# A change to a kernel

A Trainium2 kernel in raw Bass. Each change is traced through the code before it is run; then its result is given, and at the end why.

## The inputs

The reference program's inputs, by name, type and shape:

~~~text
x: float32 [128, 64, 128]
adj: float32 [128, 64, 64]
L0_gnn_W: float32 [128, 128]
L0_gnn_b: float32 [128]
L0_gnn_gamma: float32 [128]
L0_gnn_beta: float32 [128]
L1_gnn_We1: float32 [256, 128]
L1_gnn_be1: float32 [128]
L1_gnn_ge: float32 [128]
L1_gnn_bge: float32 [128]
L1_gnn_We2: float32 [128, 128]
L1_gnn_be2: float32 [128]
L1_gnn_Wn1: float32 [256, 128]
L1_gnn_bn1: float32 [128]
L1_gnn_gn: float32 [128]
L1_gnn_bgn: float32 [128]
L1_gnn_Wn2: float32 [128, 128]
L1_gnn_bn2: float32 [128]
~~~

## The kernel

This version passes the check below. Parts that the changes do not touch are left out, as marked.

~~~python
from contextlib import ExitStack
import numpy as np
import concourse.bass as bass
from concourse import mybir
F32 = mybir.dt.float32
F32R = mybir.dt.float32r
ACT = mybir.ActivationFunctionType
ALU = mybir.AluOpType
AX = mybir.AxisListType
P = 128
NB = 128
N = 64
D = 128
GB = 4
NG = NB // GB
JH = 2
JW = N // JH
Q = P // JW
T = N // Q
GE = JH * GB * T
CH = 512
NC = NB * N // CH
PAIRS = CH // P
EPS0, EPS1 = 1e-3, 1e-5
C_ID, C_OFF, C_OFFE, C_CEN, C_BM, C_SEL = 0, 128, 256, 384, 512, 520
C_ALL = C_SEL + T * P
TB = 4
AW = N // TB
R_B, R_A, R_S, R_END = 0, 2 * JW, 2 * JW + 2 * AW, 2 * JW + 2 * AW + 4 * GB
CHUNKS = [(0, 3), (3, 3), (6, 3), (9, 3), (12, 2), (14, 2)]
CK = len(CHUNKS) * JH
LAG = 3
OPERAND, TURN = 1, 5
def constants():
# ... lines 35 to 40 left out
    q, jj = e // JW, e % JW
    for jh in range(JH):
        for g in range(GB):
            for t in range(T):
                c[:, C_OFFE + (jh * GB + g) * T + t] = Q * t + q != JW * jh + jj
    for part in range(4):
        for g in range(GB):
            c[R_S + GB * part + g, C_BM + 4 * (part % 2) + g] = 1
    sel = c[:, C_SEL:].reshape(P, T, P)
# ... lines 50 to 63 left out
def build(nc, x, adj, consts, w, out):
    with ExitStack() as ctx:
        def sb(name, shape, dt=F32):
            return ctx.enter_context(nc.sbuf_tensor(name, shape, dt))
        def sem(name):
            return ctx.enter_context(nc.semaphore(name))
        psum = ctx.enter_context(nc.psum_tensor("psum", [P, 8 * 512], F32))
        bank = [psum[:, 512 * i:512 * i + 512] for i in range(8)]
        x1T = sb("x1T", [P, NB * N])
        hT = sb("hT", [P, NB * N])
        wE = sb("wE", [P, NG * GE])
        rE = sb("rE", [P, NG * GE])
        cst = sb("cst", [P, C_SEL])
        wt = {n: sb(n, [P, D]) for n in ("W", "Wa", "Wb", "We2", "Wna", "Wnb", "Wn2", "Wag", "Wbg")}
# ... lines 78 to 80 left out
        cols = sb("cols", [P, 16])
        B0, GAM, BET, BE1, BN1, GN, BGN, BE1C, BN1C, EPSC, MEAN4 = 0, 1, 2, 3, 4, 5, 6, 7, 8, 9, 11
        bn2row = sb("bn2row", [1, D])
        be1row = sb("be1row", [1, D])
        ones = sb("ones", [P, D])
        ident = cst[:, C_ID:C_ID + P]
        pick = [sb(f"pick{i}", [P, T * P], F32R) for i in range(JH)]
        nodes = [sb(f"nodes{i}", [P, TB * GB * D], F32R) for i in range(JH)]
        big = sb("big", [P, 4 * 1536])
# ... lines 90 to 92 left out
        Xhi = [x2[:, 0:GB * D] for x2 in X2]
        Xlo = [x2[:, GB * D:2 * GB * D] for x2 in X2]
# ... lines 95 to 97 left out
        adM_d = nc.dram_tensor("adM_d", [NC, P, CH], F32, kind="Internal").ap()
        s_d = nc.dram_tensor("s_d", [NG, JH, 4, GB * T, P], F32, kind="Internal").ap()
        x_d = nc.dram_tensor("x_d", [NG, 2 * P, GB * D], F32, kind="Internal").ap()
# ... lines 101 to 103 left out
        with nc.Block() as block:
            @block.sync
            def _(sp):
                n = 0
                for dst, src in ([(cst[:], consts[:, 0:C_SEL]), (big[:, 0:T * P], consts[:, C_SEL:C_ALL]),
                                  (wt["W"][:], w["L0_gnn_W"]), (wt["Wa"][:], w["L1_gnn_We1"][0:D, :]),
                                  (wt["Wb"][:], w["L1_gnn_We1"][D:2 * D, :]), (wt["We2"][:], w["L1_gnn_We2"]),
                                  (wt["Wna"][:], w["L1_gnn_Wn1"][0:D, :]), (wt["Wnb"][:], w["L1_gnn_Wn1"][D:2 * D, :]),
                                  (wt["Wn2"][:], w["L1_gnn_Wn2"]),
                                  (ge_b[:], w["L1_gnn_ge"].partition_broadcast(P)),
                                  (bge_b[:], w["L1_gnn_bge"].partition_broadcast(P)),
                                  (be2_b[:], w["L1_gnn_be2"].partition_broadcast(P)),
                                  (bn2row[:], w["L1_gnn_bn2"].unsqueeze(0))]
                                 + [(cols[:, c:c + 1], w[name].unsqueeze(1)) for name, c in col_of.items()]):
                    sp.dma_start(dst, src).then_inc(w_in, 16)
                    n += 16
                assert n == 16 * 20
            @block.tensor
            def _(pe):
                pe.wait_ge(w_in, 320)
                pe.matmul(bank[0][:, 0:2], cst[:, C_CEN:C_CEN + P], cols[:, BE1:BE1 + 2], start=True, stop=True).then_inc(w_psum, 1)
                pe.wait_ge(w_cols, 1)
                pe.matmul(bank[1][0:1, 0:D], cols[:, BE1C:BE1C + 1], ident, start=True, stop=True).then_inc(w_psum, 1)
            @block.scalar
            def _(act):
                act.wait_ge(w_in, 320)
                for jh in range(JH):
                    act.copy(pick[jh][0:R_S, :], big[0:R_S, 0:T * P]).then_inc(w_done, 1)
            @block.vector
            def _(v):
# ... lines 134 to 139 left out
                for i, name in enumerate(("Wa", "Wb", "Wna", "Wnb")):
# ... lines 141 to 144 left out
                    v.wait_ge(w_ready, r + 2)
                    v.tensor_scalar(wt[name][:], wt[name][:], m, None, ALU.subtract).then_inc(w_ready, 1)
                    r += 3
                v.wait_ge(w_ready, r)
                v.tensor_tensor(wt["Wag"][:], wt["Wa"][:], ge_b[:], ALU.mult)
                v.tensor_tensor(wt["Wbg"][:], wt["Wb"][:], ge_b[:], ALU.mult)
                v.wait_ge(w_psum, 1)
                v.tensor_copy(cols[:, BE1C:BE1C + 2], bank[0][:, 0:2]).then_inc(w_cols, 1)
                v.wait_ge(w_psum, 2)
                v.tensor_tensor(be1row[:], bank[1][0:1, 0:D], ge_b[0:1, :], ALU.mult)
# ... lines 155 to 159 left out
                v.wait_ge(w_row, 2)
                v.tensor_tensor(lo, bge_b[rows, :], hi, ALU.subtract).then_inc(w_row, 1)
                for g in range(GB):
                    v.tensor_scalar(hi_g[:, D * g:D * g + D], hi, cst[rows, C_BM + g:C_BM + g + 1], None, ALU.mult).then_inc(w_row, 1)
                v.wait_ge(w_row, 3 + GB)
                for jh in range(JH):
# ... lines 166 to 168 left out
                            v.scalar_tensor_tensor(out=nodes[jh][rows, c0:c0 + D], in0=lo,
                                                   scalar=cst[rows, C_BM + 4 + g:C_BM + 5 + g],
                                                   in1=hi_g[:, D * g:D * g + D], op0=ALU.mult, op1=ALU.add)
        xin = [big[:, 0 + 512 * i:512 + 512 * i] for i in range(2)]
        adin = [big[:, 1024 + 512 * i:1536 + 512 * i] for i in range(2)]
        lin = [big[:, 2048 + 256 * i:2304 + 256 * i] for i in range(2)]
        adT = [big[:, 2560 + 512 * i:3072 + 512 * i] for i in range(2)]
        adM = [big[:, 3584 + 512 * i:4096 + 512 * i] for i in range(2)]
        yT = [big[:, 4608 + 512 * i:5120 + 512 * i] for i in range(2)]
        bn = wblk[:, 0:NB * 6]
        sc = Xf
        in0 = [sem(f"in0_{i}") for i in range(2)]
        z0, t_done, xT_done, adT_done, y_done, yT_done, h_done, hT_done, bn_done, adM_out = map(
            sem, ("z0", "t_done", "xT_done", "adT_done", "y_done", "yT_done", "h_done", "hT_done", "bn_done", "adM_out"))
        x_rows = x.rearrange("b n d -> (b n) d")
        with nc.Block() as block:
            @block.sync
            def _(sp):
                sp.wait_ge(z0, 1)
                for k in range(NC):
                    p = k % 2
                    if k >= 2:
                        sp.wait_ge(y_done, k - 1)
                    sp.dma_start(xin[p].rearrange("p (c d) -> p c d", d=D),
                                 x_rows[CH * k:CH * k + CH, :].rearrange("(c p) d -> p c d", p=P)).then_inc(in0[p], 16)
                    for b2 in range(2):
                        sp.dma_start(adin[p][N * b2:N * b2 + N, :].rearrange("p (c b j) -> p c b j", b=2, j=N)[:, :, b2, :],
                                     adj[8 * k:8 * k + 8].rearrange("(c b) i j -> b i c j", b=2)[b2]).then_inc(in0[p], 16)
                    for gg in range(2):
                        g0 = 8 * k + 4 * gg
                        for jh in range(JH):
                            sp.dma_start(lin[p][N * jh:N * jh + N, 128 * gg:128 * gg + 128].rearrange("p (q j) -> p q j", q=Q),
                                         adj[g0:g0 + GB].rearrange("g (t q) (h j) -> h (g t) q j", q=Q, h=JH)[jh]).then_inc(in0[p], 16)
            @block.tensor
            def _(pe):
                def turn(k):
                    p = k % 2
                    pe.wait_ge(in0[p], 112 * (k // 2 + 1))
                    if k >= 1:
                        pe.wait_ge(xT_done, k)
                        pe.wait_ge(adT_done, k)
                    for c in range(4):
                        pe.transpose(bank[0][:, 128 * c:128 * c + 128], xin[p][:, 128 * c:128 * c + 128], ident)
                        pe.transpose(bank[1][:, 128 * c:128 * c + 128], adin[p][:, 128 * c:128 * c + 128], ident)
                    for gg in range(2):
                        last = pe.transpose(bank[2][:, 128 * gg:128 * gg + 128], lin[p][:, 128 * gg:128 * gg + 128], ident)
                    last.then_inc(t_done, 1)
                def neighbours(k):
                    p = k % 2
                    pe.wait_ge(adT_done, k + 1)
                    if k >= 1:
                        pe.wait_ge(yT_done, k)
                    for c in range(4):
                        last = pe.matmul(bank[3][:, 128 * c:128 * c + 128], xin[p][:, 128 * c:128 * c + 128],
                                         adT[p][:, 128 * c:128 * c + 128], start=True, stop=True)
                    last.then_inc(y_done, 1)
                def product(k):
                    pe.wait_ge(yT_done, k + 1)
                    if k >= 1:
                        pe.wait_ge(hT_done, k)
                    pe.matmul(bank[4][:], wt["W"][:], yT[k % 2], start=True, stop=True).then_inc(h_done, 1)
                for k in range(NC + 2):
                    if k < NC:
                        turn(k)
                    if 1 <= k <= NC:
                        neighbours(k - 1)
                    if k >= 2:
                        product(k - 2)
            @block.scalar
            def _(act):
                for k in range(NC + 2):
                    if k < NC:
                        act.wait_ge(t_done, k + 1)
                        act.copy(x1T[:, CH * k:CH * k + CH], bank[0][:]).then_inc(xT_done, 1)
                    if 1 <= k <= NC:
                        act.wait_ge(y_done, k)
                        if k >= 3:
                            act.wait_ge(h_done, k - 2)
                        act.copy(yT[(k - 1) % 2], bank[3][:]).then_inc(yT_done, 1)
                    if k >= 2:
                        act.wait_ge(h_done, k - 1)
                        act.activation(hT[:, CH * (k - 2):CH * (k - 1)], bank[4][:], ACT.Identity,
                                       bias=cols[:, B0:B0 + 1]).then_inc(hT_done, 1)
            @block.vector
            def _(v):
                v.memset(adin[0], 0.0)
                v.memset(adin[1], 0.0).then_inc(z0, 1)
                for k in range(NC + 2):
                    p = k % 2
                    if k < NC:
                        v.wait_ge(t_done, k + 1)
                        if k >= 2:
                            v.wait_ge(y_done, k - 1)
                            v.wait_ge(adM_out, 16 * (k - 1))
                        v.tensor_copy(adT[p], bank[1][:])
                        v.tensor_tensor(adM[p].rearrange("p (c n) -> p c n", n=P), bank[1][:].rearrange("p (c n) -> p c n", n=P),
                                        cst[:, C_OFF:C_OFF + P].unsqueeze(1).broadcast_to([P, PAIRS, P]), ALU.mult)
                        v.tensor_tensor(wE[:, 256 * k:256 * k + 256].rearrange("p (c n) -> p c n", n=P),
                                        bank[2][:, 0:256].rearrange("p (c n) -> p c n", n=P),
                                        cst[:, C_OFFE:C_OFFE + P].unsqueeze(1).broadcast_to([P, 2, P]), ALU.mult).then_inc(adT_done, 1)
                    if k >= 2:
                        v.wait_ge(hT_done, k - 1)
                        for b in range(8 * (k - 2), 8 * (k - 1)):
                            last = v.bn_stats(bn[:, 6 * b:6 * b + 6], hT[:, N * b:N * b + N])
                        last.then_inc(bn_done, 1)
            @block.gpsimd
            def _(pool):
                for k in range(NC):
                    pool.wait_ge(adT_done, k + 1)
                    if k >= 1:
                        pool.wait_ge(adM_out, 16 * k)
                    pool.dma_start(adM_d[k], adM[k % 2]).then_inc(adM_out, 16)
                pool.wait_ge(adM_out, 16 * NC)
        a_dve, a_act, hn_done, s_done = map(sem, ("a_dve", "a_act", "hn_done", "s_done"))
        SW = 2048
        with nc.Block() as block:
            @block.vector
            def _(v):
                n = 0
                def then(ins):
                    nonlocal n
                    n += 1
                    ins.then_inc(a_dve, 1)
                    v.wait_ge(a_dve, n)
                st = bn.rearrange("p (b s) -> p b s", s=6)
                me, ve, mo, vo = (st[:, :, i] for i in (1, 2, 4, 5))
                mean, var, tmp = big[:, 0:128], big[:, 128:256], big[:, 256:384]
                scale, shift = sc[:, 0:128], sc[:, 128:256]
                then(v.tensor_tensor(mean, me, mo, ALU.add))
                then(v.tensor_tensor(tmp, me, mo, ALU.subtract))
                then(v.tensor_tensor(tmp, tmp, tmp, ALU.mult))
                then(v.tensor_tensor(var, ve, vo, ALU.add))
                then(v.tensor_scalar(var, var, 1.0 / N, None, ALU.mult))
                then(v.tensor_scalar(mean, mean, 0.5, None, ALU.mult))
                v.scalar_tensor_tensor(out=var, in0=tmp, scalar=0.25, in1=var, op0=ALU.mult, op1=ALU.add).then_inc(hn_done, 1)
                v.wait_ge(a_act, 1)
                then(v.reciprocal(scale, tmp))
                then(v.tensor_scalar(scale, scale, cols[:, GAM:GAM + 1], None, ALU.mult))
                then(v.tensor_tensor(tmp, mean, scale, ALU.mult))
                then(v.tensor_scalar(shift, tmp, -1.0, cols[:, BET:BET + 1], ALU.mult, ALU.add))
                nb = SW // N
                for k in range(NB * N // SW):
                    h = hT[:, SW * k:SW * k + SW].rearrange("p (b n) -> p b n", n=N)
                    then(v.tensor_tensor(h, h, scale[:, nb * k:nb * k + nb].unsqueeze(2).broadcast_to([P, nb, N]), ALU.mult))
                    v.tensor_tensor(h, h, shift[:, nb * k:nb * k + nb].unsqueeze(2).broadcast_to([P, nb, N]), ALU.add).then_inc(hn_done, 1)
                for k in range(NB * N // SW):
                    v.wait_ge(a_act, k + 2)
                    c = slice(SW * k, SW * k + SW)
                    v.tensor_tensor(x1T[:, c], x1T[:, c], hT[:, c], ALU.add).then_inc(s_done, 1)
                v.memset(wblk[:], 0.0)
                v.wait_ge(s_done, NB * N // SW)
            @block.scalar
            def _(act):
                act.wait_ge(hn_done, 1)
                act.activation(big[:, 256:384], big[:, 128:256], ACT.Sqrt, bias=cols[:, EPSC:EPSC + 1]).then_inc(a_act, 1)
                for k in range(NB * N // SW):
                    act.wait_ge(hn_done, k + 2)
                    c = slice(SW * k, SW * k + SW)
                    act.activation(hT[:, c], hT[:, c], ACT.Silu).then_inc(a_act, 1)
        AT = [big[:, 0 + 512 * i:512 + 512 * i] for i in range(2)]
        BT = [big[:, 1024 + 512 * i:1536 + 512 * i] for i in range(2)]
        A2 = [big[:, 2048 + 512 * i:2560 + 512 * i] for i in range(2)]
        B2 = [big[:, 3072 + 512 * i:3584 + 512 * i] for i in range(2)]
        ab_psum, ab_done, gram_done, var_done, gram_free = map(sem, ("ab_psum", "ab_done", "gram_done", "var_done", "gram_free"))
        with nc.Block() as block:
            @block.tensor
            def _(pe):
                def ab(k):
                    if k >= 1:
                        pe.wait_ge(ab_done, 4 * k)
                    pe.matmul(bank[0][:], wt["Wa"][:], x1T[:, CH * k:CH * k + CH], start=True, stop=True)
                    pe.matmul(bank[1][:], wt["Wb"][:], x1T[:, CH * k:CH * k + CH], start=True, stop=True).then_inc(ab_psum, 1)
                def gram(k):
                    p = k % 2
                    pe.wait_ge(ab_done, 4 * k + 4)
                    if k >= 2:
                        pe.wait_ge(var_done, k - 1)
                    for gg in range(2):
                        o = bank[2 + p][:, 128 * gg:128 * gg + 128]
                        view = lambda m: m[:, 256 * gg:256 * gg + 256].rearrange("p (g t q) -> p q g t", g=GB, q=Q)
                        for jh in range(JH):
                            for g in range(GB):
                                c0 = (jh * GB + g) * T
                                b0 = 256 * gg + N * g + JW * jh
                                for q in range(Q):
                                    pe.matmul(o[JW * q:JW * q + JW, c0:c0 + T], B2[p][:, b0:b0 + JW], ones[:, 0:T],
                                              start=(gg + jh + g == 0), stop=False, skip_group_check=True)
                        for q in range(Q):
                            pe.matmul(o[JW * q:JW * q + JW, :], ones[:, 0:JW],
                                      view(A2[p])[:, q].unsqueeze(1).broadcast_to([P, JH, GB, T]),
                                      start=False, stop=False, skip_group_check=True)
                        for jh in range(JH):
                            for g in range(GB):
                                for q in range(Q):
                                    c0 = (jh * GB + g) * T
                                    b0 = 256 * gg + N * g + JW * jh
                                    last = pe.matmul(o[JW * q:JW * q + JW, c0:c0 + T], BT[p][:, b0:b0 + JW],
                                                     view(AT[p])[:, q, g], start=False, stop=True, skip_group_check=True)
                    last.then_inc(gram_done, 1)
                for k in range(NC + 1):
                    if k < NC:
                        ab(k)
                    if k >= 1:
                        gram(k - 1)
            @block.scalar
            def _(act):
                for k in range(NC):
                    p = k % 2
                    act.wait_ge(ab_psum, k + 1)
                    if k >= 2:
                        act.wait_ge(gram_done, k - 1)
                    act.mul(AT[p], bank[0][:], 2.0).then_inc(ab_done, 1)
                    act.activation(A2[p], bank[0][:], ACT.Square).then_inc(ab_done, 1)
                    act.activation(BT[p], bank[1][:], ACT.Identity, bias=cols[:, BE1C:BE1C + 1]).then_inc(ab_done, 1)
                    act.activation(B2[p], bank[1][:], ACT.Square, bias=cols[:, BE1C:BE1C + 1]).then_inc(ab_done, 1)
            @block.vector
            def _(v):
                for k in range(NC):
                    v.wait_ge(gram_done, k + 1)
                    v.tensor_scalar(rE[:, 256 * k:256 * k + 256], bank[2 + k % 2][:, 0:256], 1.0 / D, 0.0,
                                    ALU.mult, ALU.max).then_inc(var_done, 1)
        sE = hT[:, 0:NG * GE]
        sq_done, st_psum, st_done, st_hi = map(sem, ("sq_done", "st_psum", "st_done", "st_hi"))
        s_out = [sem(f"s_out{i}") for i in range(2)]
        sHi, sLo = Xhi, Xlo
        with nc.Block() as block:
            @block.scalar
            def _(act):
                act.activation(sE, rE[:], ACT.Sqrt, bias=cols[:, EPSC + 1:EPSC + 2]).then_inc(sq_done, 1)
                for k in range(NG // 4):
                    act.wait_ge(st_psum, k + 1)
                    if k >= 2:
                        act.wait_ge(s_out[k % 2], 128 * (k // 2))
                    act.copy(sHi[k % 2], bank[k % 2][:]).then_inc(st_hi, 1)
            @block.vector
            def _(v):
                v.wait_ge(sq_done, 1)
                v.reciprocal(rE[:], sE)
                for k in range(NG // 4):
                    v.wait_ge(st_hi, k + 1)
                    v.tensor_tensor(sLo[k % 2], bank[k % 2][:], sHi[k % 2].bitcast(F32), ALU.subtract).then_inc(st_done, 1)
            @block.tensor
            def _(pe):
                pe.wait_ge(sq_done, 1)
                for k in range(NG // 4):
                    if k >= 2:
                        pe.wait_ge(st_done, k - 1)
                    for c in range(4):
                        last = pe.transpose(bank[k % 2][:, 128 * c:128 * c + 128], sE[:, 512 * k + 128 * c:512 * k + 128 * c + 128], ident)
                    last.then_inc(st_psum, 1)
            @block.sync
            def _(sp):
                for k in range(NG // 4):
                    sp.wait_ge(st_done, k + 1)
                    for part, src in enumerate((sHi[k % 2], sLo[k % 2])):
                        for jh in range(JH):
                            rows = src[GB * T * jh:GB * T * (jh + 1), :].bitcast(F32).rearrange("p (c e) -> p c e", e=P)
                            for twice in range(2):
                                sp.dma_start(s_d[4 * k:4 * k + 4, jh, 2 * part + twice].rearrange("c r e -> r c e"),
                                             rows).then_inc(s_out[k % 2], 16)
                for p in range(2):
                    sp.wait_ge(s_out[p], 128 * (NG // 8))
        gsT = hT
        z = [big[:, 1536 * i:1536 * i + 1536] for i in range(4)]
        hbuf = [psum[:, 1536 * i:1536 * i + 1536] for i in range(2)]
# ... lines 434 to 439 left out
        def chunk(c):
            return (c // len(CHUNKS),) + CHUNKS[c % len(CHUNKS)]
        with nc.Block() as block:
            @block.sync
            def _(sp):
                def load(g, par):
                    sp.wait_ge(x_lo, g + 1)
                    sp.dma_start(x_d[bass.ds(g, 1)].rearrange("o (p h) n -> (o p) h n", h=2),
                                 X2[par][:].bitcast(F32).rearrange("p (h n) -> p h n", h=2)).then_inc(x_out, 16)
                    sp.wait_ge(x_out, g * 16 + 16)
                    for jh in range(JH):
                        if not (isinstance(g, int) and g < 1):
                            sp.wait_ge(h_ready, g * CK + (CK // JH * (jh + 1) - CK))
                        b0 = P + 2 * JW * jh
                        sp.dma_start(nodes[jh][R_B:R_A, :].bitcast(F32).rearrange("p (b n) -> p b n", b=TB),
                                     x_d[bass.ds(g, 1), b0:b0 + 2 * JW].rearrange("o p n -> (o p) n")
                                     .unsqueeze(1).broadcast_to([2 * JW, TB, GB * D])).then_inc(op_in[jh], 16)
                        sp.dma_start(nodes[jh][R_A:R_S, :].bitcast(F32).rearrange("p (b n) -> p b n", b=TB),
                                     x_d[bass.ds(g, 1), 0:P].rearrange("o (b p) n -> (o p) b n", b=TB)).then_inc(op_in[jh], 16)
                        sp.dma_start(pick[jh][R_S:R_END, :].bitcast(F32),
                                     s_d[bass.ds(g, 1), jh].rearrange("o c (g t) e -> (o c g) (t e)", g=GB)).then_inc(op_in[jh], 16)
                load(0, 0)
                load(1, 1)
                with sp.Fori(0, NG // 2 - 1) as i:
                    load(i * 2 + 2, 0)
                    load(i * 2 + 3, 1)
            LOADS = 3 * 16
            @block.gpsimd
            def _(pool):
                def operand(g):
                    pool.wait_ge(x_psum, g)
                    pool.tensor_copy(x1s[:], x1T[:, bass.ds(g * (GB * N), GB * N)]).then_inc(x1s_ready, 1)
                    pool.wait_ge(x1s_ready, g + 1)
                def split(g, par):
                    pool.wait_ge(xf_ready, g + 1)
                    pool.tensor_tensor(Xlo[par], Xf[:], Xhi[par].bitcast(F32), ALU.subtract).then_inc(x_lo, 1)
                    pool.wait_ge(x_lo, g + 1)
                def weights(g, jh):
                    if not (isinstance(g, int) and g < 1):
                        pool.wait_ge(sum_done, g * CK + (CK // JH * (jh + 1) - CK))
                    half = GB * T * 32
                    for q in range(Q):
                        src = wE[JW * q:JW * q + JW, bass.ds(g * GE + GB * T * jh, GB * T)].rearrange("p (g h t) -> p g h t", g=GB, h=2)
                        whole = wblk[JW * q:JW * q + JW, half * jh:half * jh + half]
                        dst = bass.AP(whole.tensor, whole.offset + 8 * q,
                                      [list(whole.ap[0]), [T * 32, GB], [8 * 32, 2], [33, 8]])
                        pool.tensor_copy(dst, src).then_inc(w_blk, 1)
                        pool.wait_ge(w_blk, g * (2 * Q) + (Q * jh + q + 1))
                def group(g, par, last=False):
                    weights(g, 0)
                    if not last:
                        operand(g + 1)
                        split(g + 1, 1 - par)
                    weights(g, 1)
                operand(0)
                split(0, 0)
                group(0, 0)
                with pool.Fori(0, NG // 2 - 1) as i:
                    group(i * 2 + 1, 1)
                    group(i * 2 + 2, 0)
                group(NG - 1, 1, last=True)
# ... lines 501 to 544 left out
                def turn(g, last=False):
                    pe.wait_ge(gs_ready, g + 1)
                    if not last:
                        pe.wait_ge(xf_ready, g + 3)
                    for hf in range(2):
                        ins = pe.transpose(psT[:, P * hf:P * hf + P], gs[:, D * hf:D * hf + D], ident)
                    ins.then_inc(gsT_psum, 1)
# ... lines 552 to 573 left out
            def _(v):
                def group(g, par, half):
                    for c in range(CK):
                        jh, t0, nt = chunk(c)
                        k = g * CK + c
                        v.wait_ge(h_ready, k + 1)
                        if not (isinstance(k, int) and k < 4):
                            v.wait_ge(sum_done, k - 3)
                        r = rE[:, bass.ds(g * GE + GB * T * jh, GB * T)].rearrange("p (g t) -> p t g", t=T)[:, t0:t0 + nt, :]
                        v.tensor_tensor(z[c % 4][:, 0:GB * D * nt].rearrange("p (t g f) -> p t g f", g=GB, f=D),
                                        hbuf[c % 2][:, 0:GB * D * nt].rearrange("p (t g f) -> p t g f", g=GB, f=D),
                                        r.unsqueeze(3).broadcast_to([P, nt, GB, D]), ALU.mult).then_inc(z_ready, 1)
                steps(v, NG, group, 2, 0)
# ... lines 587 to 636 left out
            def _(sp):
                for k in range(NC):
                    if k >= 2:
                        sp.wait_ge(m_psum, k - 1)
                    sp.dma_start(adm[k % 2], adM_d[k]).then_inc(ad_in[k % 2], 16)
            @block.tensor
            def _(pe):
                def message(k):
                    pe.wait_ge(ad_in[k % 2], 16 * (k // 2 + 1))
                    if k >= 1:
                        pe.wait_ge(m_done, k)
                    pe.matmul(bank[0][:], wt["We2"][:], gsT[:, CH * k:CH * k + CH], start=True, stop=False)
                    pe.matmul(bank[0][:], be2_b[:], adm[k % 2], start=False, stop=True).then_inc(m_psum, 1)
                def hidden(k):
                    pe.wait_ge(m_done, k + 1)
                    if k >= 1:
                        pe.wait_ge(n_done, 2 * k)
                    pe.matmul(bank[1][:], wt["Wna"][:], x1T[:, CH * k:CH * k + CH], start=True, stop=False)
                    pe.matmul(bank[1][:], wt["Wnb"][:], msg[k % 2][:], start=False, stop=True).then_inc(n_psum, 1)
                def variance(k):
                    pe.wait_ge(n_done, 2 * k + 2)
                    if k >= 1:
                        pe.wait_ge(sd_done, k)
                    pe.matmul(bank[2][:], ones[:], sq[k % 2], start=True, stop=True).then_inc(v_psum, 1)
                for k in range(NC + 2):
                    if k < NC:
                        message(k)
                    if 1 <= k <= NC:
                        hidden(k - 1)
                    if k >= 2:
                        variance(k - 2)
            @block.scalar
            def _(act):
                for k in range(NC + 2):
                    if k < NC:
                        act.wait_ge(m_psum, k + 1)
                        if k >= 2:
                            act.wait_ge(n_psum, k - 1)
                        act.copy(msg[k % 2][:], bank[0][:]).then_inc(m_done, 1)
                    if 1 <= k <= NC:
                        c = slice(CH * (k - 1), CH * k)
                        act.wait_ge(n_psum, k)
                        if k >= 3:
                            act.wait_ge(v_psum, k - 2)
                        act.activation(hc[:, c], bank[1][:], ACT.Identity, bias=cols[:, BN1C:BN1C + 1]).then_inc(n_done, 1)
                        act.activation(sq[(k - 1) % 2], bank[1][:], ACT.Square, bias=cols[:, BN1C:BN1C + 1]).then_inc(n_done, 1)
                    if k >= 2:
                        act.wait_ge(v_psum, k - 1)
                        if k >= 4:
                            act.wait_ge(u_done, k - 3)
                        act.activation(sd[k % 2], bank[2][:], ACT.Sqrt, scale=1.0 / D, bias=cols[:, EPSC + 1:EPSC + 2]).then_inc(sd_done, 1)
            @block.vector
            def _(v):
                for k in range(NC):
                    c = slice(CH * k, CH * k + CH)
                    v.wait_ge(sd_done, k + 1)
                    v.reciprocal(sd[k % 2], sd[k % 2]).then_inc(rr_done, 1)
                    v.wait_ge(rr_done, k + 1)
                    v.wait_ge(n_done, 2 * k + 2)
                    v.tensor_tensor(hc[:, c], hc[:, c], sd[k % 2], ALU.mult).then_inc(u_done, 1)
# ... lines 697 to 704 left out
            def _(act):
                for k in range(NC):
                    if k >= 2:
                        act.wait_ge(o_psum, k - 1)
                    act.activation(g2[k % 2], hc[:, CH * k:CH * k + CH], ACT.Gelu, scale=cols[:, GN:GN + 1],
                                   bias=cols[:, BGN:BGN + 1]).then_inc(g2_done, 1)
            @block.tensor
            def _(pe):
                for k in range(NC):
                    pe.wait_ge(g2_done, k + 1)
                    if k >= 2:
                        pe.wait_ge(o_done, k - 1)
                    o = bank[k % 2]
                    for c in range(PAIRS):
                        r = slice(P * c, P * c + P)
                        pe.matmul(o[:, r], g2[k % 2][:, r], wt["Wn2"][:], start=(c == 0), stop=False, skip_group_check=True)
                        pe.matmul(o[:, r], x1T[:, CH * k + P * c:CH * k + P * c + P], ident, start=False, stop=False, skip_group_check=True)
                        ins = pe.matmul(o[:, r], ones[0:1, :], bn2row[0:1, :], start=False, stop=True, skip_group_check=True)
                    ins.then_inc(o_psum, 1)
            @block.vector
            def _(v):
                for k in range(NC):
                    v.wait_ge(o_psum, k + 1)
                    if k >= 2:
                        v.wait_ge(o_out[k % 2], 16 * (k // 2))
                    v.tensor_copy(ob[k % 2], bank[k % 2][:]).then_inc(o_done, 1)
            @block.sync
            def _(sp):
                for k in range(NC):
                    sp.wait_ge(o_done, k + 1)
                    sp.dma_start(out_rows[CH * k:CH * k + CH, :].rearrange("(c p) d -> p c d", p=P),
                                 ob[k % 2].rearrange("p (c d) -> p c d", d=D)).then_inc(o_out[k % 2], 16)
                for p in range(2):
                    sp.wait_ge(o_out[p], 16 * (NC // 2))
NAMES = ["L0_gnn_W", "L0_gnn_b", "L0_gnn_gamma", "L0_gnn_beta", "L1_gnn_We1", "L1_gnn_be1", "L1_gnn_ge", "L1_gnn_bge",
         "L1_gnn_We2", "L1_gnn_be2", "L1_gnn_Wn1", "L1_gnn_bn1", "L1_gnn_gn", "L1_gnn_bgn", "L1_gnn_Wn2", "L1_gnn_bn2"]
def kernel(**inputs):
# ... lines 742 to 746 left out
    ap = {n: nc.dram_tensor(n, a.shape, mybir.dt.from_np(a.dtype), kind="ExternalInput").ap() for n, a in arrays.items()}
    out = nc.dram_tensor("out", (NB, N, D), F32, kind="ExternalOutput").ap()
# ... lines 749 to 752 left out
~~~

## The check

Each version is built for the chip and then run in the instruction-level simulator with its race detector on. The run must end, and the outputs must be finite and agree with the reference within bounds. A version can fail by a data race, a semaphore race, a deadlock, NaN or inf, wrong values, a read of memory that it has not written, or a refusal by the build. The simulator fills memory that was never written with NaN and refuses most reads of bytes that still belong to an earlier tile. The race detector takes semaphore waits and drains, with what follows from them, as order. Queue order serves between TensorE's matmuls and transposes, except in the row-tile case below; on another engine it does not order a compute instruction's write after an earlier compute instruction's read, whatever the distance. It also counts as data races, when nothing orders them, two engines on one PSUM bank and 32-partition quadrant, reads included; two matmuls from different row tiles of one tiling mode into one bank and quadrant; and two Pool instructions in which different Q7 cores both read or both write the same 16 partitions, the cores being counted from each operand's start partition. A wait on an engine's compute instruction covers its earlier compute instructions. Most reads of SBUF or PSUM bytes last written under another tensor's name are refused, padding included.

## Change 1, to the kernel above

~~~diff
--- before.py
+++ after.py
@@ -22,7 +22,7 @@
 NC = NB * N // CH
 PAIRS = CH // P
 EPS0, EPS1 = 1e-3, 1e-5
-C_ID, C_OFF, C_OFFE, C_CEN, C_BM, C_SEL = 0, 128, 256, 384, 512, 520
+C_ID, C_OFF, C_OFFE, C_CEN, C_NB, C_BM, C_SEL = 0, 128, 256, 384, 512, 1024, 1032
 C_ALL = C_SEL + T * P
 TB = 4
 AW = N // TB
@@ -43,6 +43,9 @@
         for g in range(GB):
             for t in range(T):
                 c[:, C_OFFE + (jh * GB + g) * T + t] = Q * t + q != JW * jh + jj
+    for b in range(2):
+        for jh in range(JH):
+            c[N * b + JW * jh + jj, C_NB + (b * JH + jh) * P + e] = 1
     for part in range(4):
         for g in range(GB):
             c[R_S + GB * part + g, C_BM + 4 * (part % 2) + g] = 1
@@ -169,27 +172,28 @@
                             v.scalar_tensor_tensor(out=nodes[jh][rows, c0:c0 + D], in0=lo,
                                                    scalar=cst[rows, C_BM + 4 + g:C_BM + 5 + g],
                                                    in1=hi_g[:, D * g:D * g + D], op0=ALU.mult, op1=ALU.add)
-        xin = [big[:, 0 + 512 * i:512 + 512 * i] for i in range(2)]
-        adin = [big[:, 1024 + 512 * i:1536 + 512 * i] for i in range(2)]
-        lin = [big[:, 2048 + 256 * i:2304 + 256 * i] for i in range(2)]
+        xin = [hT[:, CH * k:CH * k + CH] for k in range(NC)]
+        adin = [big[:, 512 * i:512 + 512 * i] for i in range(4)]
+        lin = [rE[:, 256 * k:256 + 256 * k] for k in range(NC)]
         adT = [big[:, 2560 + 512 * i:3072 + 512 * i] for i in range(2)]
         adM = [big[:, 3584 + 512 * i:4096 + 512 * i] for i in range(2)]
         yT = [big[:, 4608 + 512 * i:5120 + 512 * i] for i in range(2)]
         bn = wblk[:, 0:NB * 6]
         sc = Xf
-        in0 = [sem(f"in0_{i}") for i in range(2)]
+        in0 = [sem(f"in0_{i}") for i in range(4)]
         z0, t_done, xT_done, adT_done, y_done, yT_done, h_done, hT_done, bn_done, adM_out = map(
             sem, ("z0", "t_done", "xT_done", "adT_done", "y_done", "yT_done", "h_done", "hT_done", "bn_done", "adM_out"))
         x_rows = x.rearrange("b n d -> (b n) d")
+        t_banks = [(bank[0], bank[1], bank[2]), (bank[5], bank[6], bank[7])]
         with nc.Block() as block:
             @block.sync
             def _(sp):
                 sp.wait_ge(z0, 1)
                 for k in range(NC):
-                    p = k % 2
-                    if k >= 2:
-                        sp.wait_ge(y_done, k - 1)
-                    sp.dma_start(xin[p].rearrange("p (c d) -> p c d", d=D),
+                    p = k % 4
+                    if k >= 4:
+                        sp.wait_ge(t_done, k - 3)
+                    sp.dma_start(xin[k].rearrange("p (c d) -> p c d", d=D),
                                  x_rows[CH * k:CH * k + CH, :].rearrange("(c p) d -> p c d", p=P)).then_inc(in0[p], 16)
                     for b2 in range(2):
                         sp.dma_start(adin[p][N * b2:N * b2 + N, :].rearrange("p (c b j) -> p c b j", b=2, j=N)[:, :, b2, :],
@@ -197,21 +201,22 @@
                     for gg in range(2):
                         g0 = 8 * k + 4 * gg
                         for jh in range(JH):
-                            sp.dma_start(lin[p][N * jh:N * jh + N, 128 * gg:128 * gg + 128].rearrange("p (q j) -> p q j", q=Q),
+                            sp.dma_start(lin[k][N * jh:N * jh + N, 128 * gg:128 * gg + 128].rearrange("p (q j) -> p q j", q=Q),
                                          adj[g0:g0 + GB].rearrange("g (t q) (h j) -> h (g t) q j", q=Q, h=JH)[jh]).then_inc(in0[p], 16)
             @block.tensor
             def _(pe):
                 def turn(k):
-                    p = k % 2
-                    pe.wait_ge(in0[p], 112 * (k // 2 + 1))
-                    if k >= 1:
-                        pe.wait_ge(xT_done, k)
-                        pe.wait_ge(adT_done, k)
+                    p = k % 4
+                    x_bank, ad_bank, lin_bank = t_banks[k % 2]
+                    pe.wait_ge(in0[p], 112 * (k // 4 + 1))
+                    if k >= 2:
+                        pe.wait_ge(xT_done, k - 1)
+                        pe.wait_ge(adT_done, k - 1)
                     for c in range(4):
-                        pe.transpose(bank[0][:, 128 * c:128 * c + 128], xin[p][:, 128 * c:128 * c + 128], ident)
-                        pe.transpose(bank[1][:, 128 * c:128 * c + 128], adin[p][:, 128 * c:128 * c + 128], ident)
+                        pe.transpose(x_bank[:, 128 * c:128 * c + 128], xin[k][:, 128 * c:128 * c + 128], ident)
+                        pe.transpose(ad_bank[:, 128 * c:128 * c + 128], adin[p][:, 128 * c:128 * c + 128], ident)
                     for gg in range(2):
-                        last = pe.transpose(bank[2][:, 128 * gg:128 * gg + 128], lin[p][:, 128 * gg:128 * gg + 128], ident)
+                        last = pe.transpose(lin_bank[:, 128 * gg:128 * gg + 128], lin[k][:, 128 * gg:128 * gg + 128], ident)
                     last.then_inc(t_done, 1)
                 def neighbours(k):
                     p = k % 2
@@ -219,7 +224,7 @@
                     if k >= 1:
                         pe.wait_ge(yT_done, k)
                     for c in range(4):
-                        last = pe.matmul(bank[3][:, 128 * c:128 * c + 128], xin[p][:, 128 * c:128 * c + 128],
+                        last = pe.matmul(bank[3][:, 128 * c:128 * c + 128], xin[k][:, 128 * c:128 * c + 128],
                                          adT[p][:, 128 * c:128 * c + 128], start=True, stop=True)
                     last.then_inc(y_done, 1)
                 def product(k):
@@ -239,7 +244,7 @@
                 for k in range(NC + 2):
                     if k < NC:
                         act.wait_ge(t_done, k + 1)
-                        act.copy(x1T[:, CH * k:CH * k + CH], bank[0][:]).then_inc(xT_done, 1)
+                        act.copy(x1T[:, CH * k:CH * k + CH], t_banks[k % 2][0][:]).then_inc(xT_done, 1)
                     if 1 <= k <= NC:
                         act.wait_ge(y_done, k)
                         if k >= 3:
@@ -251,8 +256,7 @@
                                        bias=cols[:, B0:B0 + 1]).then_inc(hT_done, 1)
             @block.vector
             def _(v):
-                v.memset(adin[0], 0.0)
-                v.memset(adin[1], 0.0).then_inc(z0, 1)
+                v.memset(big[:, 0:4 * 512], 0.0).then_inc(z0, 1)
                 for k in range(NC + 2):
                     p = k % 2
                     if k < NC:
@@ -260,11 +264,12 @@
                         if k >= 2:
                             v.wait_ge(y_done, k - 1)
                             v.wait_ge(adM_out, 16 * (k - 1))
-                        v.tensor_copy(adT[p], bank[1][:])
-                        v.tensor_tensor(adM[p].rearrange("p (c n) -> p c n", n=P), bank[1][:].rearrange("p (c n) -> p c n", n=P),
+                        _, ad_bank, lin_bank = t_banks[p]
+                        v.tensor_copy(adT[p], ad_bank[:])
+                        v.tensor_tensor(adM[p].rearrange("p (c n) -> p c n", n=P), ad_bank[:].rearrange("p (c n) -> p c n", n=P),
                                         cst[:, C_OFF:C_OFF + P].unsqueeze(1).broadcast_to([P, PAIRS, P]), ALU.mult)
                         v.tensor_tensor(wE[:, 256 * k:256 * k + 256].rearrange("p (c n) -> p c n", n=P),
-                                        bank[2][:, 0:256].rearrange("p (c n) -> p c n", n=P),
+                                        lin_bank[:, 0:256].rearrange("p (c n) -> p c n", n=P),
                                         cst[:, C_OFFE:C_OFFE + P].unsqueeze(1).broadcast_to([P, 2, P]), ALU.mult).then_inc(adT_done, 1)
                     if k >= 2:
                         v.wait_ge(hT_done, k - 1)
@@ -329,105 +334,131 @@
         BT = [big[:, 1024 + 512 * i:1536 + 512 * i] for i in range(2)]
         A2 = [big[:, 2048 + 512 * i:2560 + 512 * i] for i in range(2)]
         B2 = [big[:, 3072 + 512 * i:3584 + 512 * i] for i in range(2)]
-        ab_psum, ab_done, gram_done, var_done, gram_free = map(sem, ("ab_psum", "ab_done", "gram_done", "var_done", "gram_free"))
+        nbs = [big[:, 4096 + 4 * i:4100 + 4 * i] for i in range(2)]
+        b2s = [big[:, 4112 + 16 * i:4128 + 16 * i] for i in range(2)]
+        sE = hT[:, 0:NG * GE]
+        ab_psum, ab_done, nb_psum, nb_done, gram_done, add_done, var_done, sq_done, st_psum, st_hi, st_done = map(
+            sem, ("ab_psum", "ab_done", "nb_psum", "nb_done", "gram_done", "add_done", "var_done", "sq_done",
+                  "st_psum", "st_hi", "st_done"))
+        s_out = [sem(f"s_out{i}") for i in range(2)]
+        half = lambda k: slice(256 * (k % 2), 256 * (k % 2) + 256)
         with nc.Block() as block:
             @block.tensor
             def _(pe):
                 def ab(k):
-                    if k >= 1:
-                        pe.wait_ge(ab_done, 4 * k)
-                    pe.matmul(bank[0][:], wt["Wa"][:], x1T[:, CH * k:CH * k + CH], start=True, stop=True)
-                    pe.matmul(bank[1][:], wt["Wb"][:], x1T[:, CH * k:CH * k + CH], start=True, stop=True).then_inc(ab_psum, 1)
+                    if k >= 2:
+                        pe.wait_ge(ab_done, 4 * k - 4)
+                    a_bank, b_bank = bank[4 * (k % 2)], bank[4 * (k % 2) + 1]
+                    pe.matmul(a_bank[:], wt["Wa"][:], x1T[:, CH * k:CH * k + CH], start=True, stop=True)
+                    pe.matmul(b_bank[:], wt["Wb"][:], x1T[:, CH * k:CH * k + CH], start=True, stop=True).then_inc(ab_psum, 1)
                 def gram(k):
                     p = k % 2
                     pe.wait_ge(ab_done, 4 * k + 4)
                     if k >= 2:
                         pe.wait_ge(var_done, k - 1)
                     for gg in range(2):
+                        if gg == 1:
+                            if k >= 1:
+                                pe.wait_ge(add_done, 2 * k - 1)
+                            for c in range(PAIRS):
+                                last = pe.matmul(bank[6][:, c:c + 1], B2[p][:, P * c:P * c + P], ones[:, 0:1],
+                                                 start=(c == 0), stop=True, skip_group_check=True)
+                            last.then_inc(nb_psum, 1)
                         o = bank[2 + p][:, 128 * gg:128 * gg + 128]
                         view = lambda m: m[:, 256 * gg:256 * gg + 256].rearrange("p (g t q) -> p q g t", g=GB, q=Q)
-                        for jh in range(JH):
-                            for g in range(GB):
-                                c0 = (jh * GB + g) * T
-                                b0 = 256 * gg + N * g + JW * jh
-                                for q in range(Q):
-                                    pe.matmul(o[JW * q:JW * q + JW, c0:c0 + T], B2[p][:, b0:b0 + JW], ones[:, 0:T],
-                                              start=(gg + jh + g == 0), stop=False, skip_group_check=True)
                         for q in range(Q):
                             pe.matmul(o[JW * q:JW * q + JW, :], ones[:, 0:JW],
                                       view(A2[p])[:, q].unsqueeze(1).broadcast_to([P, JH, GB, T]),
-                                      start=False, stop=False, skip_group_check=True)
+                                      start=(gg == 0), stop=False, skip_group_check=True)
                         for jh in range(JH):
                             for g in range(GB):
                                 for q in range(Q):
                                     c0 = (jh * GB + g) * T
                                     b0 = 256 * gg + N * g + JW * jh
-                                    last = pe.matmul(o[JW * q:JW * q + JW, c0:c0 + T], BT[p][:, b0:b0 + JW],
-                                                     view(AT[p])[:, q, g], start=False, stop=True, skip_group_check=True)
+                                    pe.matmul(o[JW * q:JW * q + JW, c0:c0 + T], BT[p][:, b0:b0 + JW],
+                                              view(AT[p])[:, q, g], start=False, stop=True, skip_group_check=True)
+                    pe.wait_ge(nb_done, k + 1)
+                    for b in range(2):
+                        for jh in range(JH):
+                            o = bank[6][:, 64:80].rearrange("p (c h d b) -> p h b c d", h=JH, d=2, b=2)[:, jh, b]
+                            m = C_NB + (b * JH + jh) * P
+                            last = pe.matmul(o, cst[:, m:m + P], nbs[p].rearrange("p (c d) -> p c d", d=2),
+                                             start=(b + jh == 0), stop=True, skip_group_check=True)
                     last.then_inc(gram_done, 1)
-                for k in range(NC + 1):
+                def turn(k):
+                    pe.wait_ge(sq_done, k + 1)
+                    if k >= 1:
+                        pe.wait_ge(st_done, k)
+                    for c in range(2):
+                        last = pe.transpose(bank[7][:, 256 * (k % 2) + P * c:256 * (k % 2) + P * c + P],
+                                            sE[:, 256 * k + P * c:256 * k + P * c + P], ident)
+                    last.then_inc(st_psum, 1)
+                for k in range(NC + 3):
                     if k < NC:
                         ab(k)
-                    if k >= 1:
+                    if 1 <= k <= NC:
                         gram(k - 1)
+                    if k >= 3:
+                        turn(k - 3)
             @block.scalar
             def _(act):
-                for k in range(NC):
-                    p = k % 2
-                    act.wait_ge(ab_psum, k + 1)
-                    if k >= 2:
-                        act.wait_ge(gram_done, k - 1)
-                    act.mul(AT[p], bank[0][:], 2.0).then_inc(ab_done, 1)
-                    act.activation(A2[p], bank[0][:], ACT.Square).then_inc(ab_done, 1)
-                    act.activation(BT[p], bank[1][:], ACT.Identity, bias=cols[:, BE1C:BE1C + 1]).then_inc(ab_done, 1)
-                    act.activation(B2[p], bank[1][:], ACT.Square, bias=cols[:, BE1C:BE1C + 1]).then_inc(ab_done, 1)
+                for k in range(NC + 4):
+                    if k < NC:
+                        p = k % 2
+                        a_bank, b_bank = bank[4 * p], bank[4 * p + 1]
+                        act.wait_ge(ab_psum, k + 1)
+                        if k >= 2:
+                            act.wait_ge(gram_done, k - 1)
+                        act.mul(AT[p], a_bank[:], 2.0).then_inc(ab_done, 1)
+                        act.activation(A2[p], a_bank[:], ACT.Square).then_inc(ab_done, 1)
+                        act.activation(BT[p], b_bank[:], ACT.Identity, bias=cols[:, BE1C:BE1C + 1]).then_inc(ab_done, 1)
+                        act.activation(B2[p], b_bank[:], ACT.Square, bias=cols[:, BE1C:BE1C + 1]).then_inc(ab_done, 1)
+                    if 2 <= k <= NC + 1:
+                        act.wait_ge(var_done, k - 1)
+                        act.activation(sE[:, 256 * (k - 2):256 * (k - 1)], rE[:, 256 * (k - 2):256 * (k - 1)], ACT.Sqrt,
+                                       bias=cols[:, EPSC + 1:EPSC + 2]).then_inc(sq_done, 1)
+                    if k >= 4:
+                        batch = (k - 4) // 2
+                        act.wait_ge(st_psum, k - 3)
+                        if batch >= 2:
+                            act.wait_ge(s_out[batch % 2], 128 * (batch // 2))
+                        act.copy(Xhi[batch % 2][:, half(k - 4)], bank[7][:, half(k - 4)]).then_inc(st_hi, 1)
             @block.vector
             def _(v):
-                for k in range(NC):
-                    v.wait_ge(gram_done, k + 1)
-                    v.tensor_scalar(rE[:, 256 * k:256 * k + 256], bank[2 + k % 2][:, 0:256], 1.0 / D, 0.0,
-                                    ALU.mult, ALU.max).then_inc(var_done, 1)
-        sE = hT[:, 0:NG * GE]
-        sq_done, st_psum, st_done, st_hi = map(sem, ("sq_done", "st_psum", "st_done", "st_hi"))
-        s_out = [sem(f"s_out{i}") for i in range(2)]
-        sHi, sLo = Xhi, Xlo
-        with nc.Block() as block:
-            @block.scalar
-            def _(act):
-                act.activation(sE, rE[:], ACT.Sqrt, bias=cols[:, EPSC + 1:EPSC + 2]).then_inc(sq_done, 1)
-                for k in range(NG // 4):
-                    act.wait_ge(st_psum, k + 1)
-                    if k >= 2:
-                        act.wait_ge(s_out[k % 2], 128 * (k // 2))
-                    act.copy(sHi[k % 2], bank[k % 2][:]).then_inc(st_hi, 1)
-            @block.vector
-            def _(v):
-                v.wait_ge(sq_done, 1)
-                v.reciprocal(rE[:], sE)
-                for k in range(NG // 4):
-                    v.wait_ge(st_hi, k + 1)
-                    v.tensor_tensor(sLo[k % 2], bank[k % 2][:], sHi[k % 2].bitcast(F32), ALU.subtract).then_inc(st_done, 1)
-            @block.tensor
-            def _(pe):
-                pe.wait_ge(sq_done, 1)
-                for k in range(NG // 4):
-                    if k >= 2:
-                        pe.wait_ge(st_done, k - 1)
-                    for c in range(4):
-                        last = pe.transpose(bank[k % 2][:, 128 * c:128 * c + 128], sE[:, 512 * k + 128 * c:512 * k + 128 * c + 128], ident)
-                    last.then_inc(st_psum, 1)
+                for k in range(NC + 3):
+                    if k >= 3:
+                        batch = (k - 3) // 2
+                        v.wait_ge(st_hi, k - 2)
+                        v.tensor_tensor(Xlo[batch % 2][:, half(k - 3)], bank[7][:, half(k - 3)],
+                                        Xhi[batch % 2][:, half(k - 3)].bitcast(F32), ALU.subtract).then_inc(st_done, 1)
+                    if k < NC:
+                        c = slice(256 * k, 256 * k + 256)
+                        v.wait_ge(nb_psum, k + 1)
+                        v.tensor_copy(nbs[k % 2], bank[6][:, 0:PAIRS]).then_inc(nb_done, 1)
+                        v.wait_ge(gram_done, k + 1)
+                        b2 = bank[6][:, 64:80]
+                        v.tensor_copy(b2s[k % 2], b2).then_inc(add_done, 1)
+                        v.wait_ge(add_done, 2 * k + 1)
+                        v.tensor_tensor(rE[:, c].rearrange("p (c t) -> p c t", t=T),
+                                        bank[2 + k % 2][:, 0:256].rearrange("p (c t) -> p c t", t=T),
+                                        b2s[k % 2].unsqueeze(2).broadcast_to([P, 2 * JH * GB, T]), ALU.add).then_inc(add_done, 1)
+                        v.wait_ge(add_done, 2 * k + 2)
+                        v.tensor_scalar(rE[:, c], rE[:, c], 1.0 / D, 0.0, ALU.mult, ALU.max).then_inc(var_done, 1)
+                    if 1 <= k <= NC:
+                        v.wait_ge(sq_done, k)
+                        v.reciprocal(rE[:, 256 * (k - 1):256 * k], sE[:, 256 * (k - 1):256 * k])
             @block.sync
             def _(sp):
-                for k in range(NG // 4):
-                    sp.wait_ge(st_done, k + 1)
-                    for part, src in enumerate((sHi[k % 2], sLo[k % 2])):
+                for k in range(NC // 2):
+                    sp.wait_ge(st_done, 2 * k + 2)
+                    for part, src in enumerate((Xhi[k % 2], Xlo[k % 2])):
                         for jh in range(JH):
                             rows = src[GB * T * jh:GB * T * (jh + 1), :].bitcast(F32).rearrange("p (c e) -> p c e", e=P)
                             for twice in range(2):
                                 sp.dma_start(s_d[4 * k:4 * k + 4, jh, 2 * part + twice].rearrange("c r e -> r c e"),
                                              rows).then_inc(s_out[k % 2], 16)
                 for p in range(2):
-                    sp.wait_ge(s_out[p], 128 * (NG // 8))
+                    sp.wait_ge(s_out[p], 128 * (NC // 4))
         gsT = hT
         z = [big[:, 1536 * i:1536 * i + 1536] for i in range(4)]
         hbuf = [psum[:, 1536 * i:1536 * i + 1536] for i in range(2)]
~~~

### Trace

1. The diff in order.
 - Constants: `C_NB` = 512 is inserted, 512 columns wide; `C_BM` moves to 1024 and `C_SEL` to 1032. `cst` grows by 2048 bytes per partition. One-hot entries are written at `C_NB`.
 - Second block: `xin` becomes 16 chunks of `hT`, `adin` four slots of `big`, `lin` 16 slices of `rE`, `in0` four semaphores. The transposes alternate between banks 0, 1, 2 and 5, 6, 7, and one memset covers `big[:, 0:2048]`.
 - Gram block: `ab` alternates banks 0, 1 and 4, 5. Gram stays in 2, 3. Row norms go through bank 6 with `nbs` and `b2s`, and the former sqrt/transpose block is merged in with bank 7. New semaphores are `nb_psum`, `nb_done` and `add_done`; `gram_free` goes.

2. Constants. N=64, JW=32, Q=4, T=16, NC=16, PAIRS=4. Row `N * b + JW * jh + jj` is at most 64+32+31 = 127, and the last column block ends at 512+3*128+128 = 1024 = `C_BM`. The load `cst[:], consts[:, 0:C_SEL]` covers 0 to 1032, so `C_BM + 5 + g` is inside. The allocation of `c` and the definition of `e` are partly left out; `jj = e % JW` is printed, which fits e = 0..127. The SBUF total cannot be formed from the printed lines; growth is 2 KiB.

3. Does any load overwrite live bytes in block two? `hT` chunks end at 512*16 = 8192 and `lin` at 4096, both exact. `adin` ends at 2048 in `big`, below `adT` at 2560. Load k=4 goes to `adin[0]` after `t_done` 1, which is turn(0). k=15 goes to slot 3 after `t_done` 12, which is turn(11), the previous user of slot 3. The off-diagonal zeros come from the memset under `z0` and the DMAs rewrite only diagonal blocks.

4. Can an `in0` wait be met by the wrong DMAs? Each k issues 1+2+4 = 7 DMAs, 112 in total. Turn(4) waits 224 on `in0[0]`; load 4 starts only after turn(0), which already waited for the full 112. The increments of two trips never mix, as the Trainium skill requires of a semaphore shared by DMAs in flight.

5. `hT` now holds both x and the result. Does the activation into chunk k-2 overtake a reader? It waits `h_done` k-1, set by product(k-2), which follows neighbours(k-2) and turn(k-2) on TensorE; TensorE completes matmuls in order. Those are the only readers of `xin[k-2]`, and the loading DMA precedes them through `in0`. Closed by `act.wait_ge(h_done, k - 1)`.

6. PSUM in block two. Turn(2) reuses banks 0 to 2 after `xT_done` 1 and `adT_done` 1; turn(15) waits for 14 of each, which is trip 13. Both engines have then left those banks. While turn(1) writes 5 to 7, readers of trip 0 use 0 to 2; y is bank 3 and h bank 4. Vector's `ad_bank` and Scalar's x bank differ. The `adT` reuse still waits `y_done` k-1 and the `adM` reuse `adM_out`. No bank is shared here.

7. `ab` and Scalar. ab(2) waits `ab_done` 4, all four activations of trip 0; ab(15) waits 56 = 4*14, trip 13. `AT`, `A2`, `BT`, `B2` slot p is rewritten after `gram_done` k-1, i.e. gram(k-2), whose increment sits on its last matmul and so also covers the norm matmuls reading `B2`.

8. Accumulation bits in banks 2 and 3. For gg=0 the A2 matmuls have `start=(gg == 0)`, one per quadrant q, clearing the whole 2 KiB bank in that quadrant and writing columns 0..127. The products then add. For gg=1 nothing starts: columns 128..255 are clear, so A2 overwrites and sets them, then products add. Each column group lies within a quadrant, with K=128, so there are no distinct row tiles. The values are A2 + 2AB, lacking B2, which is now added on Vector.

9. Bank 6 bits. The norm matmuls start at c=0 and write columns 0..3 one each, overwriting. The selection matmuls start at b=jh=0 and write disjoint columns of 64..79, so the later three overwrite too. All 16 columns on 128 partitions are written before `b2` is read.

10. Does the permutation agree with rE's layout? Column pair c of `nbs` is node 128*pair + row. The output index is 8c + 4h + 2d + b with pair = 2c + d. A graph in the chunk is 2*pair + b = 4c + 2d + b, so gg = c and g = 2d + b. rE's block index is 8*gg + 4*jh + g: equal. Row e receives node 64b + 32jh + jj, the node the removed `B2[p][:, b0:b0 + JW]` matmul put there. Shapes: moving [128,2,2] to output [128,2,2]; the add is [128,16,16] with one PSUM input and one SBUF input, legal on VectorE.

11. Bank 6 between engines. PE writes norms of gram(k) after `add_done` 2k-1; for k=1 that is 1, the first increment of Vector trip 0, the `b2s` copy. For k=15 it is 29 = 2*14+1. Vector copies `nbs` after `nb_psum` while PE works in bank 2 or 3; PE's selections wait `nb_done` k+1, and Vector reads columns 64..79 only after `gram_done` k+1. Reads and writes of bank 6 alternate.

12. Vector hazards. `b2s` copy to add waits `add_done` 2k+1; add to scale waits 2k+2; these also order the next write of the same slot. `nbs[k%2]` is rewritten after an earlier `gram_done` wait covered its PE reader. The reciprocal over rE waits `sq_done` k, so Scalar has read that slice and, through `var_done`, Vector has written it. The last reciprocal at trip 16 is followed by `st_done` increments of trips 17 and 18, which SP waits for.

13. Bank 7. turn(k) waits `st_done` k, so both reads of chunk k-1 are done: Vector's subtract waits `st_hi`, i.e. Scalar's copy. Scalar at trip 4 uses `half(0)` and Vector at trip 3 uses `half(0)`, matching PE's column 256*(k%2). Two chunks make the old batch of four 128-column groups, and SP waits `st_done` 2k+2.

14. Do the Xhi slots get reused early? Batch 2 waits `s_out[0]` 128, eight DMAs of 16. Batch 7 waits `s_out[1]` 384, batches 1, 3 and 5. Vector's Xlo write follows through `st_hi`. The final wait is 128*4 = 512 for each, four batches.

15. Deadlock. First trips: act 0 needs ab(0); gram(0) in PE loop 1 needs `ab_done` 4; Vector 0 supplies `nb_done` 1. Middle: Vector 8 waits `st_hi` 6, from act 9. Act 9 needs ab(9), gram(7), `var_done` 8 (Vector 7), turn(5) and `s_out[0]` 128 (batch 0's DMAs, after Vector 4). ab(9) needs act 7; turn(5), in PE loop 8, needs `sq_done` 6 (act 7) and `st_done` 5 (Vector 7). gram(7) needs `nb_done` 8 from Vector 7, whose own head needs act 8; act 8 needs ab(8), gram(6), Vector 6, turn(4) and the same `s_out[0]` 128, all before. No edge returns to Vector 8.

16. Tail. Vector 16 needs act 17, which needs `var_done` 16 (Vector 15) and turn(13) in loop 16. Vector 18 needs act 19, needing turn(15) in loop 18, with `sq_done` 16 (act 17) and `st_done` 15 (Vector 17). Ranges NC+3, NC+4 and NC+3 reach these trips, so the chain runs out.

17. Scratch and names. `nbs` is 4096..4103 and `b2s` 4112..4143 in `big`, clear of `B2` ending at 4096. `sE` over `hT` is written by Scalar before either reader; the earlier block's Vector reads of `hT` ended under `s_done`. Every alias keeps its tensor's name.

18. Weighing: no printed line yields a fault. The riskiest new access is PE's return to bank 6 beside Vector's reads, closed by `pe.wait_ge(add_done, 2 * k - 1)` and `pe.wait_ge(nb_done, k + 1)`. What remains is the unformed SBUF total and unseen lines. The forecast is a pass.

Verdict before the run: it passes the check (chance of passing: 85 in 100).

### Result

The version passed the check.

## Why change 1 passed

A near version failed with a data race:

~~~text
PsumBankConflict: PSUM bank conflict (core 0): DVE READ(psum) and the earlier PE WRITE(psum) both use PSUM bank 6, partitions 0-31, and nothing orders them: the earlier instruction is PE instruction #332 and engine DVE is only synchronized with PE instructions through #326.
Prior Instruction I-1235 :  PE Matmult out=[dt.float32@psum_set+3079:[[4096, 128], [1, 1]]] in=[dt.float32@ones_set:[[128, 128], [1, 1]], dt.float32@big_set+3968:[[6144, 128], [1, 128]]] start_tensor_calc=False stop_tensor_calc=True tile_size=(128, 128) tile_position=(0, 0)  update:S[nb_psum]++1
[cut]
~~~

From that version to this one (the hunks that bear on the fault; 3 others are left out):

~~~diff
--- before.py
+++ after.py
@@ -355,11 +355,14 @@
                     p = k % 2
                     pe.wait_ge(ab_done, 4 * k + 4)
-                    for c in range(PAIRS):
-                        last = pe.matmul(bank[6][:, 4 * p + c:4 * p + c + 1], B2[p][:, P * c:P * c + P], ones[:, 0:1],
-                                         start=(c == 0), stop=True, skip_group_check=True)
-                    last.then_inc(nb_psum, 1)
                     if k >= 2:
                         pe.wait_ge(var_done, k - 1)
                     for gg in range(2):
+                        if gg == 1:
+                            if k >= 1:
+                                pe.wait_ge(add_done, 2 * k - 1)
+                            for c in range(PAIRS):
+                                last = pe.matmul(bank[6][:, c:c + 1], B2[p][:, P * c:P * c + P], ones[:, 0:1],
+                                                 start=(c == 0), stop=True, skip_group_check=True)
+                            last.then_inc(nb_psum, 1)
                         o = bank[2 + p][:, 128 * gg:128 * gg + 128]
                         view = lambda m: m[:, 256 * gg:256 * gg + 256].rearrange("p (g t q) -> p q g t", g=GB, q=Q)
@@ -415,19 +418,24 @@
                         act.activation(sE[:, 256 * (k - 2):256 * (k - 1)], rE[:, 256 * (k - 2):256 * (k - 1)], ACT.Sqrt,
                                        bias=cols[:, EPSC + 1:EPSC + 2]).then_inc(sq_done, 1)
-                    if k >= 3:
-                        batch = (k - 3) // 2
-                        act.wait_ge(st_psum, k - 2)
+                    if k >= 4:
+                        batch = (k - 4) // 2
+                        act.wait_ge(st_psum, k - 3)
                         if batch >= 2:
                             act.wait_ge(s_out[batch % 2], 128 * (batch // 2))
-                        act.copy(Xhi[batch % 2][:, half(k - 3)], bank[7][:, half(k - 3)]).then_inc(st_hi, 1)
+                        act.copy(Xhi[batch % 2][:, half(k - 4)], bank[7][:, half(k - 4)]).then_inc(st_hi, 1)
             @block.vector
             def _(v):
                 for k in range(NC + 3):
+                    if k >= 3:
+                        batch = (k - 3) // 2
+                        v.wait_ge(st_hi, k - 2)
+                        v.tensor_tensor(Xlo[batch % 2][:, half(k - 3)], bank[7][:, half(k - 3)],
+                                        Xhi[batch % 2][:, half(k - 3)].bitcast(F32), ALU.subtract).then_inc(st_done, 1)
                     if k < NC:
                         c = slice(256 * k, 256 * k + 256)
                         v.wait_ge(nb_psum, k + 1)
-                        v.tensor_copy(nbs[k % 2], bank[6][:, 4 * (k % 2):4 * (k % 2) + 4]).then_inc(nb_done, 1)
+                        v.tensor_copy(nbs[k % 2], bank[6][:, 0:PAIRS]).then_inc(nb_done, 1)
                         v.wait_ge(gram_done, k + 1)
-                        b2 = bank[6][:, 64 + 16 * (k % 2):80 + 16 * (k % 2)]
+                        b2 = bank[6][:, 64:80]
                         v.tensor_copy(b2s[k % 2], b2).then_inc(add_done, 1)
                         v.wait_ge(add_done, 2 * k + 1)
~~~

The riskiest place is PSUM bank 6, written by TensorE for the norms and selections and read by Vector twice per trip. In the near version, gram(k) issued the norm matmuls at its head with no wait on Vector. It relied on separate columns, `4 * p + c`.

The message's output offset 3079 is 6*512 + 7, so p = 1 and c = 3; its operand at `big` 3968 is 3072 + 512 + 384, the same `B2[1]` block. PE #332 is therefore the last norm matmul of an odd trip. Likely this is gram(1): after #326, gram(0)'s last, ab(2) adds two and the norms four, which gives 332. The Vector read is cut; likely it is the copy of `b2` after `gram_done` 1, synchronized through #326 only.

The deciding rule, from the check and the Trainium skill's PSUM page, is that two engines on one bank and 32-partition quadrant must be ordered, whatever the columns. The passing version issues the norms after `pe.wait_ge(add_done, 2 * k - 1)`: for k = 1 that is 1, the increment of trip 0's `b2s` copy. The selections likewise wait for Vector's `nbs` copy under `pe.wait_ge(nb_done, k + 1)`. The other direction, Vector's reads after TensorE's writes, is held by `v.wait_ge(nb_psum, k + 1)` and `v.wait_ge(gram_done, k + 1)`.

The trace in hindsight. The forecast was right. Step 11 decided it: beside the `nb_done` wait it named the `add_done` wait, with 1 for k = 1 and 29 for k = 15, which is the order that the near version lacked at the norms. Step 2 rested partly on the left-out definition of `e` and on an SBUF total that could not be formed; the pass settles both for this build and simulator. Steps 15 and 16 hand-traced the merged loops, and the run's completion agrees with them. Nothing here was run on a chip.

To carry over. When small results of two engines share one PSUM bank in a pipelined loop, check every next-trip write against every previous-trip read by bank and quadrant; separate columns give no protection, so a wait must order each pair.
